# A change to a kernel

A Trainium2 kernel in raw Bass. Each change is traced through the code before it is run; then its result is given, and at the end why.

## The inputs

From the reference program:

~~~python
kernel_name = 'mk_metaformer_d4_conv_nhwc256_r2_53a775'
~~~

The reference program's inputs, by name, type and shape:

~~~text
x: float32 [8, 32, 32, 128]
L0_conv_w_in: float32 [128, 128]
L0_conv_b_in: float32 [128]
L0_conv_dw_kernel: float32 [3, 3, 1, 128]
L0_conv_dw_bias: float32 [128]
L0_conv_ln_gamma: float32 [128]
L0_conv_ln_beta: float32 [128]
L0_conv_w_off: float32 [128, 144]
L0_conv_b_off: float32 [144]
L0_conv_w_mask: float32 [128, 72]
L0_conv_b_mask: float32 [72]
L0_conv_w_out: float32 [128, 128]
L0_conv_b_out: float32 [128]
L0_ffn_U_i: float32 [128, 128]
L0_ffn_V_i: float32 [128, 128]
L0_ffn_b_i: float32 [128]
L0_ffn_U_f: float32 [128, 128]
L0_ffn_V_f: float32 [128, 128]
L0_ffn_b_f: float32 [128]
L0_ffn_U_c: float32 [128, 128]
L0_ffn_V_c: float32 [128, 128]
L0_ffn_b_c: float32 [128]
L0_ffn_U_o: float32 [128, 128]
L0_ffn_V_o: float32 [128, 128]
L0_ffn_b_o: float32 [128]
L1_conv_gamma_k: float32 [1, 1, 8, 128]
L1_conv_gamma_s: float32 [3, 3, 128, 1]
L1_conv_beta: float32 [128]
L1_conv_beta_outside: float32 [128]
L1_conv_gamma_outside: float32 [128]
L1_ffn_attention_mask: float32 [8, 1, 1, 2048]
L1_ffn_wr: float32 [128, 1]
L1_ffn_br: float32 [1]
L1_ffn_w1: float32 [128, 512]
L1_ffn_b1: float32 [512]
L1_ffn_w2: float32 [512, 128]
L1_ffn_b2: float32 [128]
L2_conv_in_w: float32 [128, 384]
L2_conv_in_b: float32 [384]
L2_conv_out_w: float32 [128, 128]
L2_conv_out_b: float32 [128]
L2_conv_gamma: float32 [128]
L2_conv_beta: float32 [128]
L2_ffn_gate_w: float32 [128, 16]
L2_ffn_gate_b: float32 [16]
L2_ffn_w1: float32 [16, 128, 256]
L2_ffn_w2: float32 [16, 128, 256]
L2_ffn_w3: float32 [16, 256, 128]
L3_conv_w: float32 [3, 3, 128, 128]
L3_conv_pruning_mask: float32 [1152, 128]
L3_ffn_Wr: float32 [128, 8]
L3_ffn_br: float32 [8]
L3_ffn_ln_g: float32 [8, 128]
L3_ffn_ln_b: float32 [8, 128]
L3_ffn_W1: float32 [8, 128, 512]
L3_ffn_b1: float32 [8, 512]
L3_ffn_W2: float32 [8, 512, 128]
L3_ffn_b2: float32 [8, 128]
~~~

## The kernel

This version passes the check below. Parts that the changes do not touch are left out, as marked.

~~~python
from contextlib import ExitStack
from itertools import count
import concourse.bass as bass
from concourse import mybir
F32 = mybir.dt.float32
BF16 = mybir.dt.bfloat16
I32 = mybir.dt.int32
ALU = mybir.AluOpType
ACT = mybir.ActivationFunctionType
AX = mybir.AxisListType
C = 128
IMG, ROWS, COLS = 8, 32, 32
PIX = ROWS * COLS
TOK = IMG * PIX
HALF = PIX // 2
HROWS = ROWS // 2
PAD = ROWS + 2
# ... lines 18 to 24 stand in the diff
class Core:
    def __init__(self, nc, ctx):
        self.nc, self.ctx, self.new_sems = nc, ctx, []
        self.branch = ctx
        self.untouched = [ctx.enter_context(nc.semaphore(f"indirect{n}")) for n in range(INDIRECT)]
        self.x = self.sb(ctx, "x_t", [C, TOK])
        self.ident = self.sb(ctx, "ident", [C, C])
        self.mean_w = self.sb(ctx, "mean_w", [C, C])
        self.bank = [ctx.enter_context(nc.psum_tensor(f"bank{n}", [C, HALF], F32)) for n in range(8)]
        self.norm = Norm(self)
    def sb(self, mem, name, shape, dtype=F32):
        return mem.enter_context(self.nc.sbuf_tensor(name, shape, dtype))
    def sem(self, name):
        s = self.branch.enter_context(self.nc.semaphore(name))
        self.new_sems.append(s)
        return s
    def indirect_sem(self):
        return self.untouched.pop(0)
# ... lines 43 to 56 left out
        self.core, self.base = core, 0
# ... lines 58 to 69 left out
    def tensor(self, pe, i, src):
        n = self.base + 2 * i
        pe.wait_ge(self.s_cent, START + n)
        for h in range(2):
            out = self.mean[h][:, :] if len(src[h].shape) == 2 else self.mean[h][:, :].rearrange("c (b t) -> c b t", b=src[h].shape[1])
            pe.matmul(out, self.core.mean_w[:, :], src[h], start=True, stop=True).then_inc(self.s_mean, 1)
        pe.wait_ge(self.s_log, START + n)
        for h in range(2):
            pe.wait_ge(self.s_sq, START + n + h + 1)
            pe.matmul(self.var[h][:, :], self.core.mean_w[:, :], self.sq[h][:, :], start=True, stop=True).then_inc(self.s_var, 1)
    def scalar(self, act, i, eps):
        n = self.base + 2 * i
        act.wait_ge(self.s_var, START + n)
        for h in range(2):
            act.wait_ge(self.s_cent, START + n + h + 1)
            act.activation(self.sq[h][:, :], self.cent[h][:, :], ACT.Square).then_inc(self.s_sq, 1)
        act.wait_ge(self.s_out, START + n)
        for h in range(2):
            act.wait_ge(self.s_var, START + n + h + 1)
            act.activation(self.rstd[h][:, :], self.var[h][:, :], ACT.Ln, bias=self.eps[eps][:, 0:1]).then_inc(self.s_log, 1)
        for h in range(2):
            act.wait_ge(self.s_log, START + n + h + 1)
            act.activation(self.rstd[h][:, :], self.rstd[h][:, :], ACT.Exp, scale=-0.5).then_inc(self.s_rstd, 1)
    def vector(self, dve, i, src, dst, cols=COLS):
        self.centre(dve, i, src, cols)
        self.finish(dve, i, dst, cols)
    def centre(self, dve, i, src, cols=COLS):
        n = self.base + 2 * i
        dve.wait_ge(self.s_out, START + n)
        for h in range(2):
            dve.wait_ge(self.s_mean, START + n + h + 1)
            as_src = (lambda t: t) if len(src[h].shape) == 2 else (lambda t: t.rearrange("c (r w) -> c r w", w=cols))
            dve.tensor_tensor(as_src(self.cent[h][:, :]), src[h], as_src(self.mean[h][:, :]), ALU.subtract).then_inc(self.s_cent, 1)
    def finish(self, dve, i, dst, cols=COLS):
        n = self.base + 2 * i
        for h in range(2):
            dve.wait_ge(self.s_rstd, START + n + h + 1)
            dve.tensor_tensor(dst[h], image(self.cent[h], cols), image(self.rstd[h], cols), ALU.mult).then_inc(self.s_out, 1)
# ... lines 108 to 111 left out
def ahead(eng, count, first, start, rest):
    start(0)
    with eng.Fori(0, count - 1) as i:
        first(i)
        start(i + 1)
        rest(i)
    first(count - 1)
    rest(count - 1)
def x_halves(core, b):
    return [core.x[:, bass.ds(o, HALF)] for o in halves(b)]
def image(half, cols=COLS):
    return half[:, :].rearrange("c (r w) -> c r w", w=cols)
# ... lines 124 to 132 left out
    rows = x.rearrange("i r w c -> (i r w) c").rearrange("(i j p) c -> i p j c", p=TILE, j=TPI)
# ... lines 134 to 177 left out
    rows = out.rearrange("i r w c -> (i r w) c").rearrange("(i h j p) c -> i h p j c", p=TILE, j=4, h=2)
    with ExitStack() as mem:
        flat = [core.sb(mem, f"flat{h}", [TILE, 4, C]) for h in range(2)]
        s_turn, s_copied = core.sem("store_turned"), core.sem("store_copied")
        s_stored = [core.sem(f"store_done{h}") for h in range(2)]
        stage = [core.sb(mem, f"store_in{h}", [C, HALF]) for h in range(2)]
        s_stage = core.sem("store_staged")
# ... lines 185 to 216 left out
class Sampling:
    G, TAPS, XY = 8, 9, 2
    GC = C // G
    GT = G * TAPS
    CORNERS = 4
    CELL = CORNERS * GC
    CROWS = 3
    CW = COLS + 3
    CH = -(-(ROWS + 2) // CROWS) * CROWS
    BW, BH = CW, CH + 2
    CELLS = CH * CW * G
    TILES = TOK // TILE
    NOFF = GT * XY
    NLOG = NOFF + GT
def deformable_mixer_and_recurrence(core, args):
    S = Sampling
    table = core.nc.dram_tensor("corner_table", (IMG * S.CELLS, S.CELL), F32).ap()
    with ExitStack() as keep:
        index = core.sb(keep, "df_index", [TILE, TPI, IMG, S.GT], I32)
# ... lines 236 to 240 left out
def sample_positions(core, args, mem, table, index, weight):
    nc, norm, X, S = core.nc, core.norm, core.x, Sampling
    G, TAPS, XY, GC, GT, CORNERS, CROWS, CW, CH, BW, BH = S.G, S.TAPS, S.XY, S.GC, S.GT, S.CORNERS, S.CROWS, S.CW, S.CH, S.BW, S.BH
    CELLS, NOFF, NLOG = S.CELLS, S.NOFF, S.NLOG
    table_rows = table.rearrange("(i t p g) d -> i t p (g d)", g=G, p=CROWS * CW, i=IMG)
    sb = lambda name, dims, dt=F32: core.sb(mem, f"df_{name}", dims, dt)
# ... lines 247 to 263 left out
    part = sb("part", [TILE, 3], I32)
# ... lines 265 to 480 left out
        self.core, self.args, self.table, self.index, self.weight = core, args, table, index, weight
        S = Sampling
        sb = lambda name, dims, dt=F32: core.sb(mem, f"first_{name}", dims, dt)
        self.N = S.GT // 2
        self.own = [sb(f"own_index{k}", [TILE, self.N], I32) for k in range(2)]
        self.samples = [sb(f"samples{k}", [TILE, self.N * S.CELL]) for k in range(2)]
        self.summed = sb("summed", [TILE, C])
        self.turned = sb("turned", [C, TILE])
        self.w_out, self.b_out = sb("w_out", [C, C]), sb("b_out", [C, 1])
        self.s_par, self.s_begun, self.s_own, self.s_weighted, self.s_turn, self.s_copy, self.s_out, self.s_end = (
            core.sem(f"first_{n}") for n in ("params", "begun", "own_index", "weighted", "turned", "turned_copied", "out_product", "end"))
        self.s_sum = [core.sem(f"first_summed{k}") for k in range(2)]
# ... lines 493 to 501 left out
        S, FILL = Sampling, 1280
# ... lines 503 to 505 left out
        zeros = self.samples[0][0:PARTS, 0:FILL].rearrange("p (o f) -> p o f", o=1).broadcast_to([PARTS, 4, FILL])
# ... lines 507 to 511 left out
        S, N = Sampling, self.N
# ... lines 513 to 521 left out
    def tensor(self, pe, b):
        pe.wait_ge(self.s_par, START + 32)
        pe.wait_ge(self.s_sum[1], START + b + 1)
        pe.transpose(self.core.bank[2][:, 0:TILE], self.summed[:, :], self.core.ident[:, :]).then_inc(self.s_turn, 1)
        pe.wait_ge(self.s_copy, START + b + 1)
        pe.matmul(self.core.bank[3][:, 0:TILE], self.w_out[:, :], self.turned[:, :], start=True, stop=True).then_inc(self.s_out, 1)
    def scalar(self, act, b):
        act.wait_ge(self.s_turn, START + b + 1)
        act.activation(self.turned[:, :], self.core.bank[2][:, 0:TILE], ACT.Copy).then_inc(self.s_copy, 1)
    def vector(self, dve, b, s_done):
        S, N = Sampling, self.N
# ... lines 533 to 544 left out
        xs = self.core.x[:, bass.ds(b * PIX, TILE)]
# ... lines 546 to 548 left out
    X, norm, S = core.x, core.norm, Sampling
# ... lines 550 to 556 left out
    sb = lambda name, dims, dt=F32: core.sb(mem, f"dg_{name}", dims, dt)
    own = [sb(f"own_index{k}", [TILE, GT], I32) for k in range(2)]
    samples = [sb(f"samples{k}", [TILE, GT * CELL]) for k in range(2)]
    summed = [sb(f"summed{k}", [TILE, C]) for k in range(2)]
# ... lines 561 to 573 left out
    s_sum = [core.sem(f"dg_summed{k}") for k in range(2)]
# ... lines 575 to 578 left out
    tokens = X[:, :].rearrange("c (b j t) -> c b j t", b=IMG, j=TPI)
# ... lines 580 to 636 left out
            def finish(j):
                pe.wait_ge(s_end, START + IMG * j)
                norm.tensor(pe, j, [phase_half(j, h) for h in range(2)])
                for h in range(2):
                    pe.wait_ge(norm.s_out, START + norm.ready(j, h))
                    for g in range(NG):
                        m = NG * h + g
                        pe.wait_ge(s_gx, START + NM * j + max(0, m - 3))
                        pe.matmul(core.bank[4 + m % 4][:, :], wu[:, g, :], v[:, h * HALF:(h + 1) * HALF], start=True, stop=True).then_inc(s_gmm, 1)
                pe.wait_ge(s_gx, START + NM * (j + 1))
                pe.wait_ge(s_carry, START + j)
# ... lines 648 to 661 left out
            def finish(j):
                norm.scalar(act, j, 1e-5)
                for h in range(2):
                    for g, (_, scale) in enumerate(GATES):
                        m = NG * h + g
                        act.wait_ge(s_gmm, START + NM * j + m + 1)
                        act.activation(gx[:, :, g * IMG + 4 * h:g * IMG + 4 * h + 4].rearrange("c t b -> c b t"),
                                       core.bank[4 + m % 4][:, :].rearrange("c (b t) -> c b t", t=TILE), ACT.Identity,
                                       bias=bias[:, g:g + 1], scale=scale).then_inc(s_gx, 1)
# ... lines 671 to 705 left out
            def finish(j):
                if not isinstance(j, int):
                    add_hidden(j - 1)
                dve.wait_ge(s_end, START + IMG * j)
                norm.vector(dve, j, [phase_half(j, h) for h in range(2)], [v3[:, 4 * h:4 * h + 4] for h in range(2)], TILE)
# ... lines 711 to 718 left out
    nc, norm, X = core.nc, core.norm, core.x
# ... lines 720 to 728 left out
        s_zero, s_par, s_beta, s_v2, s_pool, s_acc, s_den, s_log, s_rsqrt, s_end = (
            core.sem(f"dv_{n}") for n in ("zero", "params", "beta", "squares", "pooled", "acc", "den", "log", "rsqrt", "end"))
# ... lines 731 to 780 left out
                def normalise(b):
                    dve.wait_ge(s_end, START + 2 * b)
                    norm.finish(dve, b, [v3[:, 0:HROWS], v3[:, HROWS:ROWS]])
# ... lines 784 to 803 left out
def routed_depth_ffn(core, args):
    nc, norm, X = core.nc, core.norm, core.x
    HID = args["L1_ffn_w1"].shape[1]
# ... lines 807 to 810 left out
        half = lambda b, h: v[:, bass.ds(b * PIX + h * HALF, HALF)]
# ... lines 812 to 819 left out
        before = core.sb(mem, "rd_before", [C, C])
# ... lines 821 to 829 left out
        (s_par, s_const, s_wide, s_wmm, s_weight, s_diag, s_tie, s_ahead, s_rank, s_coef, s_h1, s_hid, s_y, s_ysum, s_end) = (
            core.sem(f"rd_{n}") for n in ("params", "const", "wide", "weight_product", "weight", "weight_col", "ties", "ahead", "rank",
                                          "coef", "hidden_product", "hidden", "y_product", "y_weighted", "end"))
# ... lines 833 to 942 left out
def scan_mixer(core, args):
    nc, norm, X = core.nc, core.norm, core.x
    GROUPS = 4
    GC = COLS // GROUPS
    RL, IL = ROWS + 1, IMG + 1
    PC = ROWS * GC
# ... lines 949 to 951 left out
    with ExitStack() as mem:
# ... lines 953 to 965 left out
        lam_i, feed_i, fwd_i, rev_i = (by_images(f"ss_{n}_i") for n in ("lam", "feed", "fwd", "rev"))
        sig = core.sb(mem, "ss_sigmoid", [C, HALF])
        y = core.sb(mem, "ss_y", [C, PIX])
        y3 = y[:, :].rearrange("c (r w) -> c r w", w=COLS)
        flat = lambda t: t[:, :, :, :].rearrange("c a b l -> c (a b l)")
# ... lines 971 to 977 left out
        with nc.Block() as block:
# ... lines 979 to 991 left out
            def _(pool):
                for t in (inp, *lam, *og, feed, fwd, rev, lam_i, feed_i, fwd_i, rev_i):
                    pool.memset(flat(t), 0.0).then_inc(s_zero, 1)
                for q in range(GROUPS):
                    for d in range(2):
                        n = 2 * q + d
                        pool.wait_ge(s_images, START + n)
                        pool.wait_ge(s_act, START + NW * PAIRS * (q + 1))
# ... lines 1000 to 1011 stand in the diff
                    for p in range(PAIRS):
                        pe.wait_ge(s_act, START + NW * (PAIRS * q + p))
                        pe.wait_ge(s_inp, START + PAIRS * q + p)
                        for w in range(NW):
                            for i in range(2):
                                mm = pe.matmul(core.bank[w][:, i * PC:(i + 1) * PC].rearrange("c (r w) -> c r w", w=GC), wide[:, w, :],
                                               vg[:, 2 * p + i, :, bass.ds(q * GC, GC)], start=True, stop=True)
# ... lines 1019 to 1030 stand in the diff
                act.preload_act_table_set(LOG_EXP)
                with act.Fori(0, IMG) as b:
# ... lines 1033 to 1036 left out
                with act.Fori(0, GROUPS) as q:
                    act.wait_ge(s_group, START + q)
                    for p in range(PAIRS):
                        for w in range(NW):
# ... lines 1041 to 1046 left out
                            dst = (*lam, *og)[w - 1][:, 2 * p:2 * p + 2, :, 0:ROWS]
                            act.activation(dst, core.bank[w][:, :].rearrange("c (i r w) -> c i w r", i=2, w=GC), ACT.Sigmoid, bias=bias[:, w:w + 1]).then_inc(s_act, 1)
                    for d in range(2):
                        act.wait_ge(s_images, START + 2 * q + d)
                        act.wait_ge(s_feed, START + 2 * q + d + 1)
# ... lines 1052 to 1063 stand in the diff
                dve.wait_ge(s_par, START + 16 * NPAR)
                dve.tensor_copy(wide[:, 0, :], w_all[:, 0:C]).then_inc(s_wide, 1)
                for d in range(2):
# ... lines 1067 to 1075 stand in the diff
                        dve.wait_ge(s_act, START + NW * (PAIRS * q + p) + 1)
                        for i in range(2):
                            at = slice(i * PC, (i + 1) * PC)
                            ins = dve.scalar_tensor_tensor(out=inp[:, 2 * p + i, :, 0:ROWS].rearrange("c w r -> c r w"),
# ... lines 1080 to 1084 left out
                    for d in range(2):
# ... lines 1086 to 1090 left out
                        dve.tensor_tensor_scan(flat(fwd), flat(lam[d]), flat(feed), 0.0, ALU.mult, ALU.subtract)
                        dve.tensor_tensor_scan(back(rev), back(lam[d]), back(feed), 0.0, ALU.mult, ALU.subtract).then_inc(s_rows, 1)
                        dve.wait_ge(s_feed_i, START + n + 1)
# ... lines 1094 to 1099 stand in the diff
                        dve.tensor_tensor(state, state, fwd_i[:, :, :, 0:IMG].rearrange("c r w i -> c i w r"), ALU.add).then_inc(s_sum, 1)
                        dve.wait_ge(s_sum, START + n + 1)
                        dve.tensor_tensor(flat(og[d]), flat(og[d]), flat(fwd), ALU.mult).then_inc(s_prod, 1)
                    dve.wait_ge(s_prod, START + 2 * q + 2)
# ... lines 1104 to 1116 stand in the diff
    PAIR = 2
    GROUP = 4
    def __init__(self, core, mem, name, gate_w, gate_b, hid):
        nc, self.core = core.nc, core
# ... lines 1121 to 1132 stand in the diff
        self.v = sb("v", [C, PIX])
        self.rows = sb("rows", [TILE, TOK])
        self.p = sb("probs", [TILE, T * E])
        self.q = sb("scratch", [TILE, T * E])
        self.hot = [sb(f"hot{k}", [TILE, T * E]) for k in range(2)]
        self.both = sb("both", [TILE, T * E], BF16)
        self.order = sb("order", [TILE, E])
        self.top = sb("top", [TILE, T])
# ... lines 1141 to 1151 stand in the diff
        self.ones16 = sb("ones16", [TILE, TILE], BF16)
        self.zero1 = sb("zero", [TILE, 1])
        self.xin = [sb(f"slots_in{k}", [TILE, self.GROUP, C]) for k in range(2)]
        self.yout = [sb(f"slots_out{k}", [TILE, self.GROUP, C]) for k in range(2)]
        self.own = [sb(f"own_index{k}", [TILE, self.GROUP * self.PAIR], I32) for k in range(2)]
        self.gathered = [sb(f"gathered{k}", [TILE, self.GROUP * self.PAIR * C]) for k in range(2)]
        self.xt = [sb(f"slots_t{k}", [C, TILE]) for k in range(2)]
        self.w1 = [sb(f"w1_of_block{k}", [C, hid]) for k in range(2)]
        (self.s_par, self.s_const, self.s_logit, self.s_logits, self.s_turn, self.s_rows, self.s_step, self.s_exp, self.s_both, self.s_count,
         self.s_index, self.s_ids, self.s_fill, self.s_stage, self.s_begun, self.s_own, self.s_t, self.s_xt, self.s_w1, self.s_h, self.s_act,
         self.s_hid, self.s_o, self.s_y) = (
# ... lines 1163 to 1173 stand in the diff
        view = dram.rearrange("(g j p) c -> g p j c", j=self.GROUP, p=TILE)
        return view[g] if isinstance(g, int) else view[bass.ds(g, 1)].rearrange("o p j c -> p (o j) c")
    def load(self, sp):
        sp.dma_start(self.w[:, :], self.gate_w).then_inc(self.s_par, 16)
        sp.dma_start(self.b[:, :], self.gate_b.rearrange("(o e) -> o e", o=1).broadcast_to([TILE, self.E])).then_inc(self.s_par, 16)
# ... lines 1179 to 1192 left out
    def route_tensor(self, pe, b, v):
        pe.wait_ge(self.s_logits, START + b)
        for j in range(TPI):
            mm = pe.matmul(self.core.bank[4][:, j * self.E:(j + 1) * self.E], v[:, j * TILE:(j + 1) * TILE], self.w[:, :], start=True, stop=True)
        mm.then_inc(self.s_logit, 1)
    def route_vector(self, dve, b):
        E = self.E
# ... lines 1200 to 1203 left out
    def rows_tensor(self, pe, b, src):
        for h in range(2):
            pe.wait_ge(self.s_rows, START + 2 * b)
            for j in range(4):
                mm = pe.transpose(self.core.bank[6 + h][:, j * TILE:(j + 1) * TILE], src[:, h * HALF + j * TILE:h * HALF + (j + 1) * TILE], self.core.ident[:, :])
# ... lines 1209 to 1216 left out
    def choose_tensor(self, pe):
# ... lines 1218 to 1220 left out
        N = self.TILES * self.E // HALF
# ... lines 1222 to 1224 left out
    def choose_vector(self, dve):
        E, T, B, s = self.E, self.TILES, self.BLOCKS, self.s_step
# ... lines 1227 to 1265 left out
        dve.tensor_tensor(top, self.share[:, :, 0], self.share[:, :, 1], ALU.add).then_inc(s, 1)
        dve.wait_ge(s, START + next(n))
        dve.reciprocal(top, top).then_inc(s, 1)
        dve.wait_ge(s, START + next(n))
# ... lines 1270 to 1291 stand in the diff
        dve.tensor_reduce(blocks, by_expert(begun), AX.X, ALU.add).then_inc(s, 1)
# ... lines 1293 to 1311 stand in the diff
            dve.wait_ge(s, START + next(n))
# ... lines 1313 to 1321 stand in the diff
        dve.tensor_scalar(self.expert[:, :], self.expert[:, :], float(E - 1), None, ALU.min).then_inc(s, 1)
        dve.wait_ge(s, START + next(n))
        dve.tensor_copy(self.ids[:, 0, 1:B], self.expert[:, 0:B - 1]).then_inc(self.s_ids, 1)
        dve.tensor_copy(self.ids[:, 0, 0:1], self.expert[:, 0:1]).then_inc(self.s_ids, 1)
# ... lines 1326 to 1335 stand in the diff
            for k in range(2):
                act.wait_ge(self.s_scatter[k], 16 * self.GROUP * self.PAIR * p)
                stage(p, k)
    def scatter_gpsimd(self, pool):
        N = self.GROUP * self.PAIR
        pool.wait_ge(self.s_fill, START + 16 * self.GROUPS)
        pool.wait_ge(self.s_index, START + 1)
        with pool.Fori(0, IMG) as p:
# ... lines 1344 to 1394 stand in the diff
        def turn(n, j, k):
            pe.wait_ge(self.s_xt, START + lag(n))
            pe.transpose(self.core.bank[j % 2][:, 0:TILE], self.xin[k][:, j, :], self.core.ident[:, :]).then_inc(self.s_t, 1)
        def out(n, r, expert):
            pe.wait_ge(self.s_hid, START + n + 1)
            pe.wait_ge(self.s_y, START + lag(n))
# ... lines 1401 to 1407 stand in the diff
                if not is_last(n, BLOCKS):
                    if j + 1 < G:
                        turn(n + 1, j + 1, k)
                    else:
                        pe.wait_ge(self.s_in[1 - k], START + 16 * (half + 1))
# ... lines 1413 to 1421 left out
    def blocks_scalar(self, act, turned, activated, by_expert=False):
        def experts(row, g):
            return self.experts_of(mybir.EngineType.Activation, row, g) if by_expert else [None] * self.GROUP
        if by_expert:
            act.wait_ge(self.s_ids, START + self.NIDS)
        def turn(n, r, expert):
            act.wait_ge(self.s_t, START + n + 1)
# ... lines 1429 to 1435 stand in the diff
                if not is_last(n, self.BLOCKS):
                    turn(n + 1, (j + 1) % 2, after[j])
                act.wait_ge(self.s_h, START + n + 1)
                activated(n, j % 2, own[j])
        self.groups(group)(act)
    def blocks_vector(self, dve, copy_w1, gated, out, by_expert=False):
        G, DVE = self.GROUP, mybir.EngineType.DVE
# ... lines 1443 to 1446 left out
        def leave(n, j, k, expert):
# ... lines 1448 to 1454 stand in the diff
                n = G * g + j
                if not is_last(n, self.BLOCKS):
                    weights(n + 1, (j + 1) % 2, after[j])
                gated(n, j % 2)
                if j == 1:
                    dve.wait_ge(self.s_stored[k], START + 16 * (half - k))
                if j:
                    leave(n - 1, j - 1, k, before[j])
                elif not is_first(n):
                    leave(n - 1, G - 1, 1 - k, before[j])
# ... lines 1465 to 1506 stand in the diff
    return isinstance(n, int) and n == count - 1
def lag(n):
    return max(n - 1, 0) if isinstance(n, int) else n - 1
def experts_ffn(core, args):
    nc, norm, X = core.nc, core.norm, core.x
    E, _, HID = args["L2_ffn_w1"].shape
    K = HID // C
    W = HID * 2
    with ExitStack() as mem:
# ... lines 1516 to 1525 left out
        with nc.Block() as block:
# ... lines 1527 to 1540 left out
            def _(pe):
# ... lines 1542 to 1550 left out
                def first(r):
                    for c in range(2 * K):
                        mm = pe.matmul(pre[r][:, c * TILE:(c + 1) * TILE], ex.w1[r][:, c * C:(c + 1) * C], ex.xt[r][:, :], start=True, stop=True)
                    return mm
                def second(r, expert):
                    for c in range(K):
                        mm = pe.matmul(outs[r][:, 0:C], hid[r][:, c * TILE:(c + 1) * TILE], w3[:, bass.ds(expert * HID + c * C, C)],
# ... lines 1558 to 1577 left out
                def normalise(b):
                    dve.wait_ge(ex.s_turn, START + 2 * b)
                    norm.finish(dve, b, [image(ex.v[:, h * HALF:(h + 1) * HALF]) for h in range(2)])
# ... lines 1581 to 1594 left out
def sign_conv_mixer(core, args):
    nc, norm, X = core.nc, core.norm, core.x
    TAPS = 9
# ... lines 1598 to 1606 left out
        (s_par, s_zero, s_act, s_w, s_tot, s_conv, s_end) = (
            core.sem(f"sc_{n}") for n in ("params", "zero", "signs", "weights", "scale", "convolved", "end"))
# ... lines 1609 to 1665 left out
                def finish(p, k):
                    for h in range(2):
                        xs = X[:, bass.ds(p * (2 * PIX) + (k * PIX + h * HALF), HALF)]
                        dve.wait_ge(s_conv, START + 4 * p + 2 * k + h + 1)
                        dve.tensor_tensor(xs, xs, core.bank[4 + 2 * k + h][:, :], ALU.add).then_inc(s_end, 1)
# ... lines 1671 to 1683 left out
def normed_experts_ffn(core, args):
    nc, norm, X = core.nc, core.norm, core.x
    E, _, HID = args["L3_ffn_W1"].shape
# ... lines 1687 to 1763 left out
                def normalise(b):
                    norm.finish(dve, 2 * b, [image(ex.v[:, h * HALF:(h + 1) * HALF]) for h in range(2)])
                    for h in range(2):
                        dve.wait_ge(norm.s_out, START + norm.ready(2 * b, h))
                    norm.centre(dve, 2 * b + 1, [ex.v[:, h * HALF:(h + 1) * HALF] for h in range(2)])
                    dve.wait_ge(ex.s_turn, START + 2 * b)
                    norm.finish(dve, 2 * b + 1, [image(u[:, h * HALF:(h + 1) * HALF]) for h in range(2)])
# ... lines 1771 to 1783 left out
        core = Core(nc, ctx)
# ... lines 1785 to 1802 left out
~~~

## The check

Each version is built for the chip and then run in the instruction-level simulator with its race detector on. The run must end, and the outputs must be finite and agree with the reference within bounds. A version can fail by a data race, a semaphore race, a deadlock, NaN or inf, wrong values, a read of memory that it has not written, or a refusal by the build. The simulator fills memory that was never written with NaN and refuses most reads of bytes that still belong to an earlier tile. The race detector takes semaphore waits and drains, with what follows from them, as order. Queue order serves between TensorE's matmuls and transposes, except in the row-tile case below; on another engine it does not order a compute instruction's write after an earlier compute instruction's read, whatever the distance. It also counts as data races, when nothing orders them, two engines on one PSUM bank and 32-partition quadrant, reads included; two matmuls from different row tiles of one tiling mode into one bank and quadrant; and two Pool instructions in which different Q7 cores both read or both write the same 16 partitions, the cores being counted from each operand's start partition. A wait on an engine's compute instruction covers its earlier compute instructions. Most reads of SBUF or PSUM bytes last written under another tensor's name are refused, padding included.

## Change 1, to the kernel above

~~~diff
--- before.py
+++ after.py
@@ -18,7 +18,7 @@
 TILE = 128
 TPI = PIX // TILE
 START = 1
-INDIRECT = 18
+INDIRECT = 34
 LOG_EXP = "natural_log_exp_and_others"
 def halves(b):
     return [b * PIX + h * HALF for h in range(2)]
@@ -1000,12 +1000,10 @@
                         pool.tensor_copy(lam_i[:, :, :, 0:IMG], lam[d][:, :, :, 0:ROWS].rearrange("c i w r -> c r w i")).then_inc(s_lam_i, 1)
                         pool.wait_ge(s_rows, START + n + 1)
                         pool.tensor_tensor(flat(fwd), flat(fwd), flat(rev), ALU.add).then_inc(s_rows_sum, 1)
-                        pool.wait_ge(s_images, START + n + 1)
-                        pool.tensor_tensor(flat(fwd_i), flat(fwd_i), flat(rev_i), ALU.add).then_inc(s_images_sum, 1)
             @block.tensor
             def _(pe):
                 with pe.Fori(0, IMG) as b:
-                    norm.tensor(pe, b, [X[:, bass.ds(o, HALF)] for o in halves(b)])
+                    norm.tensor(pe, b, x_halves(core, b))
                 pe.wait_ge(norm.s_out, START + norm.ready(IMG - 1, 1))
                 pe.wait_ge(s_wide, START + NW)
                 with pe.Fori(0, GROUPS) as q:
@@ -1019,12 +1017,12 @@
                             mm.then_inc(s_mm, 1)
                 pe.wait_ge(s_group, START + GROUPS)
                 norm.done()
-                with pe.Fori(0, IMG) as b:
-                    norm.tensor(pe, b, [v[:, bass.ds(o, HALF)] for o in halves(b)])
+                def outputs(b):
                     pe.wait_ge(s_end, START + 2 * b)
                     for h in range(2):
                         pe.wait_ge(s_affine, START + 2 * b + h + 1)
                         pe.matmul(core.bank[4 + h][:, :], out_w[:, :], y[:, h * HALF:(h + 1) * HALF], start=True, stop=True).then_inc(s_omm, 1)
+                ahead(pe, IMG, lambda b: None, lambda b: norm.tensor(pe, b, [v[:, bass.ds(o, HALF)] for o in halves(b)]), outputs)
                 norm.base -= 2 * IMG
             @block.scalar
             def _(act):
@@ -1052,12 +1050,12 @@
                         act.activation(feed_i[:, :, :, 0:IMG], feed[:, :, :, 0:ROWS].rearrange("c i w r -> c r w i"), ACT.Copy).then_inc(s_feed_i, 1)
                 norm.done()
                 act.preload_act_table_set(LOG_EXP)
-                with act.Fori(0, IMG) as b:
-                    norm.scalar(act, b, 1e-5)
+                def affine(b):
                     for h in range(2):
                         half = y[:, h * HALF:(h + 1) * HALF]
                         act.wait_ge(norm.s_out, START + norm.ready(b, h))
                         act.activation(half, half, ACT.Identity, bias=vecs[:, 1:2], scale=vecs[:, 0:1]).then_inc(s_affine, 1)
+                ahead(act, IMG, affine, lambda b: norm.scalar(act, b, 1e-5), lambda b: None)
                 norm.base -= 2 * IMG
             @block.vector
             def _(dve):
@@ -1067,9 +1065,8 @@
                     for w, at in ((LAM + d, 2 * C + d), (OUT + d, C + d)):
                         src = w_all[:, at:at - d + C:2].rearrange("c (n e) -> c n e", e=1).broadcast_to([C, C // 2, 2])
                         dve.tensor_copy(wide[:, w, :].rearrange("c (n e) -> c n e", e=2), src).then_inc(s_wide, 1)
-                with dve.Fori(0, IMG) as b:
-                    norm.vector(dve, b, [X[:, bass.ds(o, HALF)] for o in halves(b)],
-                                [v[:, bass.ds(o, HALF)].rearrange("c (r w) -> c r w", w=COLS) for o in halves(b)])
+                ahead(dve, IMG, lambda b: norm.finish(dve, b, [image(v[:, bass.ds(o, HALF)]) for o in halves(b)]),
+                      lambda b: norm.centre(dve, b, x_halves(core, b)), lambda b: None)
                 dve.wait_ge(s_zero, START + 12)
                 with dve.Fori(0, GROUPS) as q:
                     for p in range(PAIRS):
@@ -1094,6 +1091,8 @@
                         dve.wait_ge(s_lam_i, START + n + 1)
                         dve.tensor_tensor_scan(flat(fwd_i), flat(lam_i), flat(feed_i), 0.0, ALU.mult, ALU.subtract)
                         dve.tensor_tensor_scan(back(rev_i), back(lam_i), back(feed_i), 0.0, ALU.mult, ALU.subtract).then_inc(s_images, 1)
+                        dve.wait_ge(s_images, START + n + 1)
+                        dve.tensor_tensor(flat(fwd_i), flat(fwd_i), flat(rev_i), ALU.add).then_inc(s_images_sum, 1)
                         dve.wait_ge(s_rows_sum, START + n + 1)
                         dve.wait_ge(s_images_sum, START + n + 1)
                         state = fwd[:, :, :, 0:ROWS]
@@ -1104,13 +1103,15 @@
                     dve.tensor_tensor(vg[:, :, :, bass.ds(q * GC, GC)].rearrange("c i r w -> c i w r"), og[0][:, :, :, 0:ROWS], og[1][:, :, :, 0:ROWS], ALU.add).then_inc(s_group, 1)
                 dve.wait_ge(s_group, START + GROUPS)
                 norm.done()
-                with dve.Fori(0, IMG) as b:
+                def normalise(b):
                     dve.wait_ge(s_omm, START + 2 * b)
-                    norm.vector(dve, b, [v[:, bass.ds(o, HALF)] for o in halves(b)], [y3[:, 0:HROWS], y3[:, HROWS:ROWS]])
+                    norm.finish(dve, b, [y3[:, 0:HROWS], y3[:, HROWS:ROWS]])
+                def add_outputs(b):
                     for h in range(2):
                         xs = X[:, bass.ds(b * PIX + h * HALF, HALF)]
                         dve.wait_ge(s_omm, START + 2 * b + h + 1)
                         dve.scalar_tensor_tensor(out=xs, in0=core.bank[4 + h][:, :], scalar=vecs[:, 2:3], in1=xs, op0=ALU.add, op1=ALU.add).then_inc(s_end, 1)
+                ahead(dve, IMG, normalise, lambda b: norm.centre(dve, b, [v[:, bass.ds(o, HALF)] for o in halves(b)]), add_outputs)
                 norm.base -= 2 * IMG
         norm.done(2)
 class Grouped:
@@ -1121,12 +1122,13 @@
         self.E = E = gate_w.shape[1]
         self.gate_w, self.gate_b = gate_w, gate_b
         self.TILES = T = TOK // TILE
-        self.BLOCKS = self.PAIR * T + E
+        self.BLOCKS = self.PAIR * T + 2 * E
         self.GROUPS = self.BLOCKS // self.GROUP
-        assert self.BLOCKS % self.GROUP == 0 and T * E % HALF == 0
+        self.MID = self.GROUPS // 2
+        assert self.BLOCKS % (4 * self.GROUP) == 0 and T * E % HALF == 0
         rows = (self.BLOCKS * TILE, C)
         self.xs = nc.dram_tensor(f"{name}_slot_inputs", rows, F32).ap()
-        self.ys = nc.dram_tensor(f"{name}_slot_outputs", rows, F32).ap()
+        self.ys = [nc.dram_tensor(f"{name}_slot_outputs{z}", (self.BLOCKS // 2 * TILE, C), F32).ap() for z in range(2)]
         sb = lambda n, shape, dtype=F32: core.sb(mem, f"{name}_{n}", shape, dtype)
         self.w = sb("gate_w", [C, E])
         self.b = sb("gate_b", [TILE, E])
@@ -1141,11 +1143,12 @@
         self.share = sb("share", [TILE, T, self.PAIR])
         self.slot = sb("slot", [TILE, T, self.PAIR])
         self.index = sb("index", [TILE, T, self.PAIR], I32)
+        self.index_y = sb("index_y", [TILE, T, self.PAIR], I32)
         self.limit_i = sb("limits_int", [TILE, self.BLOCKS], I32)
         self.limit = sb("limits", [TILE, self.BLOCKS])
         self.past = sb("past", [1, self.BLOCKS * E])
         self.expert = sb("expert", [1, self.BLOCKS])
-        self.small = sb("small", [TILE, 4, E])
+        self.small = sb("small", [TILE, 4, 2 * E])
         self.ids = sb("ids", [1, 3, self.BLOCKS], I32)
         self.tri = sb("before", [TILE, TILE])
         self.tri16 = sb("before16", [TILE, TILE], BF16)
@@ -1163,11 +1166,12 @@
             core.sem(f"{name}_{n}") for n in ("params", "const", "logit_products", "logits", "rows_turned", "rows_ready", "steps", "exp", "both",
                                               "counted", "index", "ids", "filled", "staged", "begun", "own_index", "slots_turned", "slots_t", "block_w1",
                                               "products", "activated", "hidden", "outputs", "outputs_out"))
-        self.s_weighted, self.s_sum, self.s_end = ([core.sem(f"{name}_{n}{k}") for k in range(2)] for n in ("weighted", "summed", "end"))
+        self.s_weighted, self.s_sum, self.s_end = ([[core.sem(f"{name}_{n}{z}{k}") for k in range(2)] for z in range(2)] for n in ("weighted", "summed", "end"))
         self.s_in = [core.sem(f"{name}_slots_in{k}") for k in range(2)]
         self.s_stored = [core.sem(f"{name}_stored{k}") for k in range(2)]
         self.s_scatter = [core.indirect_sem() for k in range(2)]
         self.s_got = [core.indirect_sem() for k in range(2)]
+        self.s_got_first = [core.indirect_sem() for i in range(IMG)]
     NCONST = 6
     NIDS = 5
     def group_rows(self, dram, g):
@@ -1270,22 +1274,25 @@
         dve.tensor_tensor(self.share[:, :, :], self.share[:, :, :],
                           top.rearrange("p (t k) -> p t k", k=1).broadcast_to([TILE, T, self.PAIR]), ALU.mult).then_inc(s, 1)
         next(n)
-        by_expert = lambda t: t.rearrange("p (e t) -> p e t", t=T)
-        of_experts = lambda t: t.rearrange("p (e t) -> p e t", t=1).broadcast_to([TILE, E, T])
+        TH = T // 2
+        by_expert = lambda t: t.rearrange("p (e t) -> p e t", t=TH)
+        of_experts = lambda t: t.rearrange("p (e t) -> p e t", t=1).broadcast_to([TILE, 2 * E, TH])
         zeros = lambda width: self.zero1[:, 0:1].broadcast_to([TILE, width])
+        part = [slice(z * TH * E, (z + 1) * TH * E) for z in range(2)]
+        def counted(bank, z):
+            n, at = divmod(z * TH * E, HALF)
+            return self.core.bank[bank + n][:, at:at + TH * E]
         tokens, upto, begun = self.q[:, :], self.p[:, :], self.gathered[0][:, 0:T * E]
         number, blocks, ends, shift = (self.small[:, r, :] for r in range(4))
-        BANKS = T * E // HALF
-        TB = T // BANKS
-        for m in range(BANKS):
-            dve.wait_ge(self.s_count, START + 2 * m + 2)
-            dve.tensor_copy(by_expert(tokens)[:, :, m * TB:(m + 1) * TB], self.core.bank[6 + m][:, :].rearrange("p (t e) -> p e t", e=E)).then_inc(s, 1)
+        dve.wait_ge(self.s_count, START + 2 * (T * E // HALF))
+        for z in range(2):
+            dve.tensor_copy(by_expert(tokens[:, part[z]]), counted(6, z).rearrange("p (t e) -> p e t", e=E)).then_inc(s, 1)
             dve.wait_ge(s, START + next(n))
         dve.tensor_tensor_scan(upto, tokens, zeros(T * E), 0.0, ALU.add, ALU.add).then_inc(s, 1)
         dve.tensor_reduce(number, by_expert(tokens), AX.X, ALU.add).then_inc(s, 1)
         next(n)
         dve.wait_ge(s, START + next(n))
-        dve.tensor_tensor(by_expert(begun), of_experts(number), self.limit[:, 0:T].rearrange("p (e t) -> p e t", e=1).broadcast_to([TILE, E, T]), ALU.is_gt).then_inc(s, 1)
+        dve.tensor_tensor(by_expert(begun), of_experts(number), self.limit[:, 0:TH].rearrange("p (e t) -> p e t", e=1).broadcast_to([TILE, 2 * E, TH]), ALU.is_gt).then_inc(s, 1)
         dve.tensor_tensor(tokens, upto, tokens, ALU.subtract).then_inc(s, 1)
         next(n)
         dve.wait_ge(s, START + next(n))
@@ -1293,19 +1300,21 @@
         dve.wait_ge(s, START + next(n))
         dve.tensor_scalar(blocks, blocks, float(TILE), None, ALU.mult).then_inc(s, 1)
         dve.wait_ge(s, START + next(n))
-        dve.tensor_tensor_scan(ends, blocks, zeros(E), 0.0, ALU.add, ALU.add).then_inc(s, 1)
-        dve.wait_ge(s, START + next(n))
+        for z in range(2):
+            own = slice(z * E, (z + 1) * E)
+            dve.tensor_tensor_scan(ends[:, own], blocks[:, own], zeros(E), float(z * (B // 2) * TILE), ALU.add, ALU.add).then_inc(s, 1)
+            dve.wait_ge(s, START + next(n))
         dve.tensor_tensor(shift, ends, blocks, ALU.subtract).then_inc(s, 1)
-        dve.tensor_tensor(number, by_expert(upto)[:, :, T - 1], number, ALU.subtract).then_inc(s, 1)
+        dve.tensor_tensor(number, by_expert(upto)[:, :, TH - 1], number, ALU.subtract).then_inc(s, 1)
         next(n)
         dve.wait_ge(s, START + next(n))
         dve.tensor_tensor(shift, shift, number, ALU.subtract).then_inc(s, 1)
         dve.wait_ge(s, START + next(n))
         dve.tensor_tensor(by_expert(tokens), by_expert(tokens), of_experts(shift), ALU.add).then_inc(s, 1)
         dve.wait_ge(s, START + next(n))
-        for m in range(BANKS):
-            dve.tensor_tensor(p[:, m * TB:(m + 1) * TB, :], self.core.bank[4 + m][:, :].rearrange("p (t e) -> p t e", e=E),
-                              tokens.rearrange("p (e t) -> p t e", t=T)[:, m * TB:(m + 1) * TB, :], ALU.add).then_inc(s, 1)
+        for z in range(2):
+            dve.tensor_tensor(self.p[:, part[z]].rearrange("p (t e) -> p t e", e=E), counted(4, z).rearrange("p (t e) -> p t e", e=E),
+                              tokens[:, part[z]].rearrange("p (e t) -> p t e", t=TH), ALU.add).then_inc(s, 1)
             dve.wait_ge(s, START + next(n))
         for k in range(self.PAIR):
             dve.tensor_tensor(self.hot[k][:, :], self.hot[k][:, :], self.p[:, :], ALU.mult).then_inc(s, 1)
@@ -1313,9 +1322,16 @@
             dve.tensor_reduce(self.slot[:, :, k], by(self.hot[k]), AX.X, ALU.add).then_inc(s, 1)
             dve.wait_ge(s, START + next(n))
         dve.tensor_copy(self.index[:, :, :], self.slot[:, :, :]).then_inc(self.s_index, 1)
+        dve.wait_ge(self.s_index, START + 1)
+        dve.tensor_scalar(self.slot[:, TH:T, :], self.slot[:, TH:T, :], float(B // 2 * TILE), None, ALU.subtract).then_inc(s, 1)
+        dve.wait_ge(s, START + next(n))
+        dve.tensor_copy(self.index_y[:, :, :], self.slot[:, :, :]).then_inc(self.s_index, 1)
         past = self.past[:, :].rearrange("p (s e) -> p s e", e=E)
-        dve.tensor_tensor(past, ends[0:1].rearrange("p (s e) -> p s e", s=1).broadcast_to([1, B, E]),
-                          self.limit[0:1, :].rearrange("p (s e) -> p s e", e=1).broadcast_to([1, B, E]), ALU.is_le).then_inc(s, 1)
+        for z in range(2):
+            own = slice(z * (B // 2), (z + 1) * (B // 2))
+            dve.tensor_tensor(past[:, own, :], ends[0:1, z * E:(z + 1) * E].rearrange("p (s e) -> p s e", s=1).broadcast_to([1, B // 2, E]),
+                              self.limit[0:1, own].rearrange("p (s e) -> p s e", e=1).broadcast_to([1, B // 2, E]), ALU.is_le).then_inc(s, 1)
+        next(n)
         dve.wait_ge(s, START + next(n))
         dve.tensor_reduce(self.expert[:, :], past, AX.X, ALU.add).then_inc(s, 1)
         dve.wait_ge(s, START + next(n))
@@ -1326,10 +1342,13 @@
         dve.tensor_copy(self.ids[:, 1, :], self.expert[:, :]).then_inc(self.s_ids, 1)
         dve.tensor_copy(self.ids[:, 2, 0:B - 1], self.expert[:, 1:B]).then_inc(self.s_ids, 1)
         dve.tensor_copy(self.ids[:, 2, B - 1:B], self.expert[:, B - 1:B]).then_inc(self.s_ids, 1)
+    def staged(self, k):
+        return self.gathered[k][:, 0:self.GROUP * C].rearrange("p (j c) -> p j c", c=C)
     def scatter_scalar(self, act):
         def stage(p, k):
-            act.activation(self.yout[k][:, :, :], self.rows[:, bass.ds((2 * p + k) * HALF, HALF)].rearrange("p (j c) -> p j c", c=C), ACT.Copy).then_inc(self.s_stage, 1)
+            act.activation(self.staged(k), self.rows[:, bass.ds((2 * p + k) * HALF, HALF)].rearrange("p (j c) -> p j c", c=C), ACT.Copy).then_inc(self.s_stage, 1)
         act.wait_ge(self.s_rows, START + 2 * IMG)
+        act.wait_ge(self.s_index, START + 1)
         stage(0, 0)
         stage(0, 1)
         with act.Fori(1, IMG) as p:
@@ -1344,51 +1363,57 @@
             for k in range(2):
                 pool.wait_ge(self.s_stage, START + 2 * p + k + 1)
                 pool.sem_inc(self.s_begun, 1)
-                pool.tensor_copy(self.own[k][:, :], self.indices(2 * p + k)).then_inc(self.s_own, 1)
+                pool.tensor_copy(self.own[k][:, :], self.indices(self.index, 2 * p + k)).then_inc(self.s_own, 1)
                 pool.wait_ge(self.s_own, START + 2 * p + k + 1)
                 pool.sem_inc(self.s_begun, 1)
                 for m in range(N):
                     pool.indirect_dma_start(self.xs[:, :], bass.IndirectOffsetOnAxis(ap=self.own[k][:, m:m + 1], axis=0),
-                                            self.yout[k][:, m // self.PAIR, :], None).then_inc(self.s_scatter[k], 16)
-    def indices(self, half):
+                                            self.staged(k)[:, m // self.PAIR, :], None).then_inc(self.s_scatter[k], 16)
+    def indices(self, index, half):
         N = self.GROUP * self.PAIR
-        return self.index[:, :, :].rearrange("p t k -> p (t k)")[:, bass.ds(half * N, N)]
+        return index[:, :, :].rearrange("p t k -> p (t k)")[:, bass.ds(half * N, N)]
     def groups(self, group):
-        pairs = (self.GROUPS - 2) // 2
+        pairs = self.MID // 2 - 1
         def run(eng):
-            group(0, 0, 0)
+            group(0, 0, 0, 0)
             with eng.Fori(0, pairs) as p:
-                group(2 * p + 1, 1, p + 1)
-                group(2 * p + 2, 0, p + 1)
-            for g in range(2 * pairs + 1, self.GROUPS):
-                group(g, g % 2, (g + 1) // 2)
+                group(2 * p + 1, 1, p + 1, 0)
+                group(2 * p + 2, 0, p + 1, 0)
+            for g in (self.MID - 1, self.MID):
+                group(g, g % 2, (g + 1) // 2, 0)
+            with eng.Fori(pairs + 1, 2 * pairs + 1) as p:
+                group(2 * p + 1, 1, p + 1, 1)
+                group(2 * p + 2, 0, p + 1, 1)
+            group(self.GROUPS - 1, 1, self.GROUPS // 2, 1)
         return run
     def experts_of(self, engine, row, g):
         _, ids = self.core.nc.values_load_multi_w_load_instructions(
             self.ids[0:1, row, bass.ds(g * self.GROUP, self.GROUP)], [engine], min_val=0, max_val=self.E - 1,
             skip_runtime_bounds_check_because="the ids are counts of experts, and their minimum with the last expert was taken")
         return ids
-    def transfers(self, k):
-        return len(range(k, self.GROUPS, 2))
     def blocks_sync(self, sp):
-        for k in range(2):
-            sp.wait_ge(self.s_scatter[k], 16 * self.GROUP * self.PAIR * IMG)
+        def scattered(images):
+            for k in range(2):
+                sp.wait_ge(self.s_scatter[k], 16 * self.GROUP * self.PAIR * images)
         def load(g, k):
             sp.dma_start(self.xin[k][:, :, :], self.group_rows(self.xs, g)).then_inc(self.s_in[k], 16)
-        def store(g, k):
+        def store(g, k, z):
             sp.wait_ge(self.s_y, START + self.GROUP * (g + 1))
-            sp.dma_start(self.group_rows(self.ys, g), self.yout[k][:, :, :]).then_inc(self.s_stored[k], 16)
+            sp.dma_start(self.group_rows(self.ys[z], g - z * self.MID), self.yout[k][:, :, :]).then_inc(self.s_stored[k], 16)
+        scattered(IMG // 2)
         load(0, 0)
-        def group(g, k, half):
+        def group(g, k, half, z):
             if not is_last(g, self.GROUPS):
                 sp.wait_ge(self.s_t, START + self.GROUP * g)
+                if isinstance(g, int) and g == self.MID - 1:
+                    scattered(IMG)
                 load(g + 1, 1 - k)
             if not is_first(g):
-                store(g - 1, 1 - k)
+                store(g - 1, 1 - k, z)
         self.groups(group)(sp)
-        store(self.GROUPS - 1, (self.GROUPS - 1) % 2)
+        store(self.GROUPS - 1, 1, 1)
         for k in range(2):
-            sp.wait_ge(self.s_stored[k], START + 16 * self.transfers(k))
+            sp.wait_ge(self.s_stored[k], START + 16 * self.MID)
     def blocks_tensor(self, pe, first, second):
         G, BLOCKS, PE = self.GROUP, self.BLOCKS, mybir.EngineType.PE
         pe.wait_ge(self.s_ids, START + self.NIDS)
@@ -1401,7 +1426,7 @@
             second(r, expert).then_inc(self.s_o, 1)
         pe.wait_ge(self.s_in[0], START + 16)
         turn(0, 0, 0)
-        def group(g, k, half):
+        def group(g, k, half, z):
             before = self.experts_of(PE, 0, g)
             for j in range(G):
                 n = G * g + j
@@ -1429,7 +1454,7 @@
             act.wait_ge(self.s_h, START + lag(n))
             turned(r, expert).then_inc(self.s_xt, 1)
         turn(0, 0, experts(1, 0)[0])
-        def group(g, k, half):
+        def group(g, k, half, z):
             after, own = experts(2, g), experts(1, g)
             for j in range(self.GROUP):
                 n = self.GROUP * g + j
@@ -1448,7 +1473,7 @@
             dve.wait_ge(self.s_o, START + n + 1)
             out(j % 2, self.yout[k][:, j, :], expert).then_inc(self.s_y, 1)
         weights(0, 0, self.experts_of(DVE, 1, 0)[0])
-        def group(g, k, half):
+        def group(g, k, half, z):
             after = self.experts_of(DVE, 2, g)
             before = self.experts_of(DVE, 0, g) if by_expert else [None] * G
             for j in range(G):
@@ -1465,42 +1490,66 @@
         self.groups(group)(dve)
         expert = self.experts_of(DVE, 1, self.GROUPS - 1)[G - 1] if by_expert else None
         leave(self.BLOCKS - 1, G - 1, (self.GROUPS - 1) % 2, expert)
+    def first_outputs(self, i):
+        N = self.GROUP * self.PAIR * C
+        return self.rows[:, i * N:(i + 1) * N]
     def combine_gpsimd(self, pool):
+        N = self.GROUP * self.PAIR
+        pool.wait_ge(self.s_index, START + 2)
         for k in range(2):
-            pool.wait_ge(self.s_stored[k], START + 16 * self.transfers(k))
-        with pool.Fori(0, IMG) as p:
+            pool.wait_ge(self.s_stored[k], START + 16 * (self.MID // 2))
+        for i in range(IMG):
+            for m in range(N):
+                t, choice = self.GROUP * i + m // self.PAIR, m % self.PAIR
+                pool.indirect_dma_start(self.first_outputs(i)[:, m * C:(m + 1) * C], None, self.ys[0][:, :],
+                                        bass.IndirectOffsetOnAxis(ap=self.index_y[:, t, choice:choice + 1], axis=0)).then_inc(self.s_got_first[i], 16)
+        for k in range(2):
+            pool.wait_ge(self.s_stored[k], START + 16 * self.MID)
+        with pool.Fori(0, IMG // 2) as p:
             for k in range(2):
-                pool.wait_ge(self.s_sum[k], START + p)
+                pool.wait_ge(self.s_sum[1][k], START + p)
                 pool.sem_inc(self.s_begun, 1)
-                pool.tensor_copy(self.own[k][:, :], self.indices(2 * p + k)).then_inc(self.s_own, 1)
+                pool.tensor_copy(self.own[k][:, :], self.indices(self.index_y, IMG + 2 * p + k)).then_inc(self.s_own, 1)
                 pool.wait_ge(self.s_own, START + 2 * IMG + 2 * p + k + 1)
                 pool.sem_inc(self.s_begun, 1)
-                for m in range(self.GROUP * self.PAIR):
-                    pool.indirect_dma_start(self.gathered[k][:, m * C:(m + 1) * C], None, self.ys[:, :],
+                for m in range(N):
+                    pool.indirect_dma_start(self.gathered[k][:, m * C:(m + 1) * C], None, self.ys[1][:, :],
                                             bass.IndirectOffsetOnAxis(ap=self.own[k][:, m:m + 1], axis=0)).then_inc(self.s_got[k], 16)
     def combine_tensor(self, pe):
-        with pe.Fori(0, IMG) as p:
+        def add(z, p, k, outputs):
+            pe.wait_ge(self.s_end[z][k], START + p)
+            pe.wait_ge(self.s_weighted[z][k], START + p + 1)
+            for j in range(self.GROUP):
+                for m in range(self.PAIR):
+                    at = (j * self.PAIR + m) * C
+                    mm = pe.matmul(self.core.bank[k][:, j * TILE:(j + 1) * TILE], outputs[:, at:at + C], self.core.ident[:, :],
+                                   start=(m == 0), stop=(m == self.PAIR - 1))
+            mm.then_inc(self.s_sum[z][k], 1)
+        for i in range(IMG):
+            add(0, i // 2, i % 2, self.first_outputs(i))
+        for k in range(2):
+            pe.wait_ge(self.s_end[0][k], START + IMG // 2)
+        with pe.Fori(0, IMG // 2) as p:
             for k in range(2):
-                pe.wait_ge(self.s_end[k], START + p)
-                pe.wait_ge(self.s_weighted[k], START + p + 1)
-                for j in range(self.GROUP):
-                    for m in range(self.PAIR):
-                        at = (j * self.PAIR + m) * C
-                        mm = pe.matmul(self.core.bank[k][:, j * TILE:(j + 1) * TILE], self.gathered[k][:, at:at + C], self.core.ident[:, :],
-                                       start=(m == 0), stop=(m == self.PAIR - 1))
-                mm.then_inc(self.s_sum[k], 1)
+                add(1, p, k, self.gathered[k])
     def combine_vector(self, dve):
         N = self.GROUP * self.PAIR
         share = self.share[:, :, :].rearrange("p t k -> p (t k)")
-        with dve.Fori(0, IMG) as p:
+        def add(z, p, k, outputs):
+            i = z * IMG + 2 * p + k
+            g = outputs.rearrange("p (m c) -> p m c", c=C)
+            w = share[:, bass.ds(i * N, N)].rearrange("p (m c) -> p m c", c=1).broadcast_to([TILE, N, C])
+            dve.tensor_tensor(g, g, w, ALU.mult).then_inc(self.s_weighted[z][k], 1)
+            xs = self.core.x[:, bass.ds(i * HALF, HALF)]
+            dve.wait_ge(self.s_sum[z][k], START + p + 1)
+            dve.tensor_tensor(xs, xs, self.core.bank[k][:, :], ALU.add).then_inc(self.s_end[z][k], 1)
+        for i in range(IMG):
+            dve.wait_ge(self.s_got_first[i], 16 * N)
+            add(0, i // 2, i % 2, self.first_outputs(i))
+        with dve.Fori(0, IMG // 2) as p:
             for k in range(2):
                 dve.wait_ge(self.s_got[k], 16 * N * (p + 1))
-                g = self.gathered[k][:, :].rearrange("p (m c) -> p m c", c=C)
-                w = share[:, bass.ds((2 * p + k) * N, N)].rearrange("p (m c) -> p m c", c=1).broadcast_to([TILE, N, C])
-                dve.tensor_tensor(g, g, w, ALU.mult).then_inc(self.s_weighted[k], 1)
-                xs = self.core.x[:, bass.ds((2 * p + k) * HALF, HALF)]
-                dve.wait_ge(self.s_sum[k], START + p + 1)
-                dve.tensor_tensor(xs, xs, self.core.bank[k][:, :], ALU.add).then_inc(self.s_end[k], 1)
+                add(1, p, k, self.gathered[k][:, :])
 def is_first(n):
     return isinstance(n, int) and n == 0
 def is_last(n, count):
~~~

### Trace

1. Hunks in order.
- `INDIRECT` 18 → 34: semaphores.
- Scan mixer, Pool: the add into `fwd_i` leaves Pool, with its wait on `s_images`. It goes to the Vector queue.
- Scan mixer, PE/ACT/DVE: plain loops become `ahead`; `y`, `v`, banks 4 and 5, `s_omm`, `s_affine`, `s_end`.
- `Grouped` sizes: `BLOCKS = 2T + 2E`, `MID`, two `ys` tensors, `index_y`, `small` with 2E columns.
- Semaphores: `s_weighted/s_sum/s_end` become `[z][k]`; `s_got_first` has 8.
- `choose_vector`: per-half counts, `ends`, `past`, second index.
- Scatter staging: `yout` → `gathered`.
- `groups`, `blocks_sync`: two loops, `z`, loads begin after half of the scatters.
- Combine: first half gathers into `rows`, second into `gathered`.

2. `INDIRECT`. Each `Grouped` took 2 + 2 and now takes 2 + 2 + 8 = 12. Two experts blocks add 16, and 18 + 16 = 34. The pop list matches.

3. Scan add. DVE issues both image scans, the second with `.then_inc(s_images, 1)`, then `dve.wait_ge(s_images, START + n + 1)`, which covers both scans, then adds into `fwd_i`. The next scan overwrites `fwd_i` and `rev_i`: `dve.wait_ge(s_images_sum, START + n + 1)` and `dve.wait_ge(s_sum, START + n + 1)` precede it. Pool's write of `lam_i` for n + 1 waits at the loop top on `s_images` START + n + 1, after the scans that read it. Closed.

4. `ahead` in the output loop: can it lock? DVE: centre(0); normalise(0), centre(1), add_outputs(0); and so on. PE: tensor(0); tensor(1), outputs(0). ACT: scalar(0); affine(0), scalar(1).
- tensor(1) needs `s_cent` of 0 and `s_sq` of 1. `s_sq` of 1 needs centre(1), which needs `s_mean` of 1 and `s_out` of 0; normalise(0) waits `s_omm` START + 0, so it goes.
- outputs(0) then needs affine(0), which ACT issues before scalar(1). normalise(1) needs `s_omm` START + 2 from outputs(0). outputs(1) needs `s_end` START + 2 from add_outputs(0), issued before normalise(1).
- Last: first(7), rest(7). No cycle.

Does normalise(1) overwrite `y` too early? `dve.wait_ge(s_omm, START + 2 * b)` covers the matmuls that read it, and these followed `s_affine`. `cent` is overwritten after `s_out`, and ACT's square precedes through `s_rstd`. `var` is guarded by `s_log`, `mean` by `s_cent`. The banks of `mean` and `var` are assigned on left-out lines. The first DVE loop keeps its instruction order.

5. Sizes. T = 64, TH = 32. Each half has 32·128·2 = 8192 slots, 64 full blocks plus at most E partial ones; B/2 = 64 + E. Enough. Growth: `index_y` 512 bytes, some hundreds to about a thousand for `past`, `ids` and limits; the total cannot be formed.

6. `choose_vector` counter. Each `.then_inc(s, 1)` needs one `next(n)`. Count copies: two incs, two nexts. Scans of `ends`: two and two. `p` adds: two and two. The `slot` subtraction: one and one. `past`: two incs, a bare `next(n)` and a waited one. Balanced. `s_count` waits for the total at once, 2·T·E/512, the old loop's last value.

Values: `counted(6, z)` takes columns z·32E on; for E = 8 that is column 256 of one bank, for E = 16 the next bank. `tokens` then has 2E segments of 32. The scan over all and `by_expert(upto)[:, :, TH - 1]` minus `number` gives each segment's begin. `shift` is `ends − blocks` minus that; `ends` of half 1 starts at B/2·128. `self.p[:, part[z]]` holds tiles 32z to 32z + 31 in (t e) order, matching the read of `tokens`. What lays counts into banks 4 to 7 is left out. `past` compares only the half's own E `ends` with its own limits, so the expert ids restart at MID.

7. Second index. `dve.wait_ge(self.s_index, START + 1)` stands before `slot[:, TH:T, :]` is changed, so the first copy is done. `index_y` is complete at START + 2, which `combine_gpsimd` waits for. Tiles 0 to 31 keep the slot (first tensor); the rest lose B/2·128.

8. Staging in `gathered`. Its `begun` use on DVE ends before the index copy, and ACT has `act.wait_ge(self.s_index, START + 1)`. `stage(p, k)` waits `s_scatter[k]` ≥ 128p, so the reads by earlier scatters are over. The later gathers into it wait for all stores, the last of which follow `scattered(IMG)`.

9. `groups`, with E = 8: GROUPS 36, MID 18, pairs 8. Groups 0; 1..16; 17, 18; p = 9..16 gives 19..34; 35. `half` is (g + 1)//2 throughout. group(18) carries z = 0 and stores 17; group(19) carries z = 1 and stores 18 at row group 0. Last `store(35, 1, 1)`. Each k has 18 stores = MID. The assert on 4·GROUP keeps MID even.

10. Half-way waits: can later increments meet them? `s_scatter[k]` ≥ 512: the fifth image's DMAs need ACT's stage(4, k), which waits for 512 itself. `s_stored[k]` at 16·9: the next store on that buffer needs outputs in `yout[k]`, written after DVE waited for the previous store, `START + 16 * (half - k)`. Neither is ambiguous.

11. Loads beside scatters. After `scattered(IMG // 2)` SP loads groups 0 and 1 of `xs` while Pool still scatters images 4 to 7 into `self.xs[:, :]`. By step 6 those rows are ≥ B/2·128; groups below MID read smaller rows, and load(18) follows `scattered(IMG)`. The bytes are disjoint. If the detector counted an indirect write as its whole operand, this would be a race; nothing printed says it does, and eight scatters to `xs[:, :]` already fly with no wait between them. The splitting of `ys` keeps gathers away from stores even by whole tensor; `xs` has no such split. This stays a residual risk.

12. Gathers into `rows`. ACT read `rows` when staging. Pool waits `s_stored[1]` START + 144, which includes store(17), issued in group(18), after SP's `scattered(IMG)` in group(17); those scatters follow all stages. Ordered. Width: 8·1024 = 8192 = TOK. DVE waits 128 on each `s_got_first[i]`, 8 gathers of 16. `own[k]` is rewritten after all scatters.

13. Combine banks 0 and 1. PE arrives after its last block; the last product needed `xt`, so ACT's read of the transposed bank is done. DVE's `s_weighted` follows its last `leave`, covering its bank reads. Per trip `s_end[z][k]` guards the bank; before half 1 PE waits `s_end[0][k]` START + 4. `rows` is multiplied after its gather and read by PE after `s_weighted`. Pool refills `gathered[k]` after `s_sum[1][k]`. `s_own` continues at START + 17, after 16 scatter increments. Indices `IMG + 2p + k` are tiles 32 onward, and `share` uses i = 8 + 2p + k. Closed.

14. No fault is established. The riskiest access is the load of `xs` while later images scatter; what closes it in bytes is the `ends` scan starting half 1 at `float(z * (B // 2) * TILE)`, with `scattered(IMG)` before load(MID). The forecast is a pass, with a data race on `xs` as the main alternative.

Verdict before the run: it passes the check (chance of passing: 69 in 100).

### Result

The version passed the check.

## Why change 1 passed

A near version failed with a data race:

~~~text
RaceCondition: Single-core race (core 0)
WRITE(ex_slots_out0) without proper synchronization with prior op READ(ex_slots_out0) that updates indirect10 to 928, but this WRITE only waited on indirect10 >= 896. The prior op is SDMA packets on SWDGE queue 0 (qPoolDynamic) engines 0,1,2,3,4,5,6,7,8,9,10,11,12,13,14,15 (#4721 on engine 0).
[cut]
~~~

From that version to this one (the hunks that bear on the fault; 4 others are left out):

~~~diff
--- before.py
+++ after.py
@@ -1343,8 +1343,11 @@
         dve.tensor_copy(self.ids[:, 2, 0:B - 1], self.expert[:, 1:B]).then_inc(self.s_ids, 1)
         dve.tensor_copy(self.ids[:, 2, B - 1:B], self.expert[:, B - 1:B]).then_inc(self.s_ids, 1)
+    def staged(self, k):
+        return self.gathered[k][:, 0:self.GROUP * C].rearrange("p (j c) -> p j c", c=C)
     def scatter_scalar(self, act):
         def stage(p, k):
-            act.activation(self.yout[k][:, :, :], self.rows[:, bass.ds((2 * p + k) * HALF, HALF)].rearrange("p (j c) -> p j c", c=C), ACT.Copy).then_inc(self.s_stage, 1)
+            act.activation(self.staged(k), self.rows[:, bass.ds((2 * p + k) * HALF, HALF)].rearrange("p (j c) -> p j c", c=C), ACT.Copy).then_inc(self.s_stage, 1)
         act.wait_ge(self.s_rows, START + 2 * IMG)
+        act.wait_ge(self.s_index, START + 1)
         stage(0, 0)
         stage(0, 1)
@@ -1366,5 +1369,5 @@
                 for m in range(N):
                     pool.indirect_dma_start(self.xs[:, :], bass.IndirectOffsetOnAxis(ap=self.own[k][:, m:m + 1], axis=0),
-                                            self.yout[k][:, m // self.PAIR, :], None).then_inc(self.s_scatter[k], 16)
+                                            self.staged(k)[:, m // self.PAIR, :], None).then_inc(self.s_scatter[k], 16)
     def indices(self, index, half):
         N = self.GROUP * self.PAIR
~~~

Blocks now start after `scattered(IMG // 2)`, while Pool still scatters the later images. The easiest place to break is the buffer those scatters read.

In the near version they read `self.yout[k][:, m // self.PAIR, :]`, and the early blocks write `self.yout[k][:, j, :]`. The message shows this: a write of `ex_slots_out0` (`yout[0]`) after a DMA read of it that takes `indirect10` to 928, with only 896 waited for.

By the counts, `indirect10` is likely `s_scatter[0]`. Each image adds 16·8 = 128, so 896 = 7·128 is ACT's wait before the last image's stage, and 928 is that image's second scatter. The message does not name the writer; likely it is DVE's `out(...)`, which inherits ACT's wait.

In the passing version stage and scatter both use `self.staged(k)`, a slice of `gathered[k]`, which no block writes. Its earlier use, `begun` in `gathered[0]`, ends before ACT's `act.wait_ge(self.s_index, START + 1)`. The gathers that refill it wait for `START + 16 * self.MID`, behind SP's `scattered(IMG)`.

The rule, from the message and the check: a write must be ordered after the DMA that still reads those bytes, here by a wait for its completion count.

On a chip. No chip run of this version is shown, and a pass in the simulator leaves that open.

The trace in hindsight. Step 8 decided it: staging in `gathered`, `s_index` before the first stage, refills after all stores. It did not say why staging had left `yout`, which blocks now write while scatters still run. Step 14 instead ranked the `xs` load as riskiest, so the near version's fault was closed without being named.

The result settles step 11's doubt for the simulator: loads of `xs` beside later scatters were not reported. The space total that step 5 left open fits, and step 6's left-out placement of counts in banks 4 to 7 works. Step 12 counted 8·16 = 128 per `s_got_first[i]`, which holds.

To carry over. When a change lets later work start before earlier indirect DMAs have finished, check every SBUF buffer those DMAs still read against what the early work writes, and compare the full completion count with the count the writer has really waited for.
